# A change to a kernel

A Trainium2 kernel in raw Bass. Each change is traced through the code before it is run; then its result is given, and at the end why.

## The inputs

From the reference program:

~~~python
kernel_name = 'mk_gnn_resnorm_d4_gnn_r32_8f9b25'
~~~

The reference program's inputs, by name, type and shape:

~~~text
x: float32 [50000, 128]
src: int32 [25000]
dst: int32 [25000]
edge_attr_16: float32 [25000, 16]
L0_gnn_W_neigh: float32 [256, 128]
L0_gnn_b_neigh: float32 [128]
L1_gnn_W1: float32 [128, 128]
L1_gnn_W2: float32 [128, 128]
L2_gnn_Wl: float32 [512, 128]
L2_gnn_bl: float32 [512]
L2_gnn_Wr: float32 [512, 128]
L2_gnn_br: float32 [512]
L2_gnn_We: float32 [512, 16]
L2_gnn_att: float32 [4, 128]
L2_gnn_conv_bias: float32 [128]
L2_gnn_g1: float32 [128]
L2_gnn_beta1: float32 [128]
L2_gnn_W1: float32 [256, 128]
L2_gnn_b1: float32 [256]
L2_gnn_W2: float32 [128, 256]
L2_gnn_b2: float32 [128]
L2_gnn_g2: float32 [128]
L2_gnn_beta2: float32 [128]
L3_gnn_W1: float32 [128, 128]
L3_gnn_att_src1: float32 [2, 64]
L3_gnn_att_dst1: float32 [2, 64]
L3_gnn_b1: float32 [128]
L3_gnn_Wsk1: float32 [128, 128]
L3_gnn_bsk1: float32 [128]
L3_gnn_W2: float32 [128, 128]
L3_gnn_att_src2: float32 [2, 64]
L3_gnn_att_dst2: float32 [2, 64]
L3_gnn_b2: float32 [128]
L3_gnn_Wsk2: float32 [128, 128]
L3_gnn_bsk2: float32 [128]
~~~

## The kernel

This version passes the check below. Parts that the changes do not touch are left out, as marked.

~~~python
from contextlib import ExitStack
import numpy as np
import concourse.bass as bass
from concourse import mybir
F32, I32, F16, BF16, U16 = mybir.dt.float32, mybir.dt.int32, mybir.dt.float16, mybir.dt.bfloat16, mybir.dt.uint16
ALU, ACT, AX = mybir.AluOpType, mybir.ActivationFunctionType, mybir.AxisListType
P = 128
D = 128
NODES, EDGES = 50000, 25000
GB = 4
BLOCK = P * GB
SLOT = 6
NB = -(-NODES // BLOCK)
NPAD = NB * BLOCK
GC, SLOTS = 7, 4
TURN = GC * SLOTS
J = TURN * -(-EDGES // (P * TURN))
# ... lines 18 to 24 left out
LOW = 256
HIGH = NPAD // LOW
# ... lines 27 to 33 left out
STEPB = 6
WORDS = STEPB + 2
STEPS = -(-(TILES + J - 1) // (HOTS * STEPB)) * HOTS * STEPB
BATCHES = STEPS // STEPB
# ... lines 38 to 45 left out
assert NPAD % LOW == 0 and HIGH <= LOW and J % TURN == 0
assert NPAD % TILE == 0 and TILES % EV == 0 and TILE_TURN % RING == 0 and LAST_TILES % 4 == 0 and LAST_TILES >= FED and EPAD % TILE == 0 and EQ <= P and J == 2 * EQ and STEPS <= 512
class Phase:
# ... lines 49 to 58 left out
    def sb(self, name, shape, dt=F32):
        return self.stack.enter_context(self.nc.sbuf_tensor(f"{self.name}_{name}", shape, dt))
    def ps(self, name, shape, dt=F32):
        return self.stack.enter_context(self.nc.psum_tensor(f"{self.name}_{name}", shape, dt))
    def sem(self, name):
        s = self.nc.alloc_semaphore(f"{self.name}_{name}")
        self.sems.append(s)
        return s
    def __enter__(self):
        return self
    def __exit__(self, *e):
        if e[0] is None:
# ... lines 71 to 75 left out
def slot_sems(ph, name, slots=SLOT):
# ... lines 77 to 81 left out
def order_sem(ph, name, per_turn=1):
# ... lines 83 to 88 left out
def done(engine, sems, turn, s, per_turn=1):
# ... lines 90 to 93 left out
def free(engine, sems, turn, s, per_turn=1):
    if sems.order:
        assert sems.base == SLOT * per_turn
        engine.wait_ge(sems[s], (turn * SLOT + s + 1) * per_turn)
        return
    assert sems.base == 1
    engine.wait_ge(sems[s], turn * per_turn + 1)
def bank_free(engine, sems, turn, s, per_turn=1, banks=1):
# ... lines 102 to 111 left out
def constants(nc, keep, stack):
    def sb(name, shape, dt=F32):
        return stack.enter_context(nc.sbuf_tensor(name, shape, dt))
    keep.ident, keep.ones = sb("ident", [P, P]), sb("ones", [P, P])
    keep.ident_h, keep.ones_h = sb("ident_h", [P, P], F16), sb("ones_h", [P, P], F16)
    keep.tri_h, keep.iota_h = sb("tri_h", [P, P], F16), sb("iota_h", [P, LOW], F16)
# ... lines 118 to 121 left out
    with Phase(nc, "const") as ph:
        node_i, from_one_i, chunk_i = ph.sb("node_i", [P, TILE], I32), ph.sb("from_one_i", [P, STEPS], I32), ph.sb("chunk_i", [P, 2], I32)
        iota_i, filled, iota_done = ph.sb("iota_i", [P, LOW], I32), ph.sem("filled"), ph.sem("iota_done")
        shaped = ph.sem("shaped")
        with nc.Block() as block:
            @block.gpsimd
            def _(pool):
# ... lines 129 to 131 left out
                pool.iota(iota_i[:, :], [[1, LOW]], base=0, channel_multiplier=0).then_inc(iota_done, 1)
# ... lines 133 to 155 left out
def sort_pass(nc, keep, name, words, digits, high, load, target):
    with Phase(nc, name, freed="written") as ph:
# ... lines 158 to 162 left out
        place = ph.sb("place", [P, SLOTS, GC])
        place_i = ph.sb("place_i", [P, SLOTS, GC], I32)
# ... lines 165 to 181 left out
        placed, go = ph.sem("placed"), ph.sem("go")
        scattered, written = slot_sems(ph, "scattered", SLOTS), slot_sems(ph, "written", SLOTS)
        with nc.Block() as block:
# ... lines 185 to 192 left out
            def _(dve):
# ... lines 194 to 202 left out
                op, by = (ALU.logical_shift_right, LOW.bit_length() - 1) if high else (ALU.bitwise_and, LOW - 1)
# ... lines 204 to 227 left out
                with dve.Fori(0, TURNS) as turn:
                    for s in range(SLOTS):
                        hot(turn, s, digs2_ready, hot2_ready)
                        dve.wait_ge(hot2_ready, turn * SLOTS + s + 1)
                        for k in range(GC):
                            c = s * GC + k
                            dve.wait_ge(run_ready, turn * TURN + c + 1)
                            dve.tensor_tensor_reduce(junk[:, c % 4, :], onehot[:, s, k, :], run_ps[c % 4][:, 0:digits],
                                                     1.0, 0.0, ALU.mult, ALU.add, place[:, s, k:k + 1]).then_inc(ranked, 1)
                        free(dve, written, turn, s)
                        dve.wait_ge(ranked, turn * TURN + (s + 1) * GC + 4)
                        dve.tensor_copy(place_i[:, s, :], place[:, s, :]).then_inc(placed, 1)
                        dve.tensor_copy(pay_s[:, s, :, :], pay[:, bass.ds(turn * TURN + s * GC, GC), :]).then_inc(placed, 1)
# ... lines 241 to 272 left out
            def _(pool):
                with pool.Fori(0, TURNS) as turn:
                    for s in range(SLOTS):
                        pool.wait_ge(placed, turn * (2 * SLOTS) + 2 * s + 2)
                        pool.sem_inc(go, 1)
                        for k in range(GC):
                            pool.indirect_dma_start(
                                out=target, out_offset=bass.IndirectOffsetOnAxis(ap=place_i[:, s, k:k + 1], axis=0),
# ... lines 281 to 283 left out
def load_edges(nc, src, dst, attr):
    def load(block, ph, pay, loaded):
        ends = ph.sb("ends", [P, 2, J], I32)
        ends_in = ph.sem("ends_in")
        n = 16 if attr is not None else 0
        @block.sync
        def _(sp):
            keys = (dst, src) if attr is not None else (src, dst)
            for i, a in enumerate(keys):
                sp.dma_start(ends[:, i, :], a.rearrange("(p j) -> p j", p=P)).then_inc(ends_in, 16)
            if attr is not None:
# ... lines 295 to 318 left out
def edge_tables(nc, keep, name, rows, words, stack, full):
    e = Edges()
    def sb(n, shape, dt=F32):
        return stack.enter_context(nc.sbuf_tensor(f"{name}_{n}", shape, dt))
# ... lines 323 to 339 left out
        ph = more.enter_context(Phase(nc, name + "t"))
        pay, key = ph.sb("pay", [P, J, words]), ph.sb("key", [P, J])
        after, before = ph.sb("after", [P, 1]), ph.sb("before", [P, 1])
# ... lines 343 to 445 left out
class Places:
    def __init__(self, engine, sem, first):
        self.engine, self.sem, self.first, self.n = engine, sem, first, 0
# ... lines 449 to 452 left out
    def wait(self, place):
        self.engine.wait_ge(self.sem, self.first + place)
# ... lines 455 to 464 left out
def attention_sum(nc, keep, name, e, agg, rows, weight, tail):
    groups = J // GC
    with Phase(nc, name) as ph:
        fixed, carry_ps = ph.sb("fixed", [P, ROW]), ph.ps("carry_ps", [P, 512])
        weighed, added, summed = ph.sem("weighed"), ph.sem("added"), ph.sem("summed")
# ... lines 470 to 472 left out
        with nc.Block() as block:
            @block.gpsimd
            def _(pool):
# ... lines 476 to 478 left out
                for g in range(groups):
                    pool.wait_ge(summed, g + 1)
# ... lines 481 to 490 left out
            def _(dve):
                dve.memset(fixed[:, :], 0.0).then_inc(cleared, 1)
                dve.tensor_copy(rows[:, :, D:ROW], tail[:, :, :].rearrange("p w j -> p j w")).then_inc(tailed, 1)
                for g in range(groups):
# ... lines 495 to 507 left out
                    dve.sem_inc(summed, 1)
# ... lines 509 to 512 left out
            def _(pe):
                pe.wait_ge(summed, groups)
                pe.matmul(carry_ps[:, 0:D], e.carry[:, :], rows[:, J - 1, 0:D], start=True, stop=True).then_inc(carried, 1)
def edge_sum(nc, keep, name, e, agg, prepare):
    out_width = agg.shape[1]
    with Phase(nc, name, freed="written") as ph:
# ... lines 519 to 523 left out
        step, summed = ph.sem("step"), ph.sem("summed")
        carried, fix_in, fix_done, fix_out = ph.sem("carried"), ph.sem("fix_in"), ph.sem("fix_done"), ph.sem("fix_out")
        with nc.Block() as block:
# ... lines 527 to 534 left out
            def _(pool):
                bound = pool.to_reg(NPAD - 1)
                pool.wait_ge(cleared, 2)
                for g in range(J // GC):
                    pool.wait_ge(summed, g + 1)
# ... lines 540 to 548 left out
            def _(dve):
# ... lines 550 to 553 left out
                for turn in range(TURNS):
                    count = Places(dve, step, turn * per_turn)
                    for s in range(SLOTS):
# ... lines 557 to 566 left out
                        dve.sem_inc(summed, 1)
                    assert count.n == per_turn
# ... lines 569 to 572 left out
            def _(pe):
                pe.wait_ge(summed, TURNS * SLOTS)
                pe.matmul(carry_ps[:, 0:D], e.carry[:, :], msg[:, SLOTS - 1, GC - 1, 0:D], start=True, stop=True)\
                    .then_inc(carried, 1)
def walk_tables(nc, keep, name, rows, words, stack, kept=None, krel_rows=None):
    e = Edges()
    if krel_rows is not None:
        e.tile_hot = kept.enter_context(nc.sbuf_tensor(f"{name}_tile_hot", [EQ, 2, STEPS], F32))
        e.chunk_hot = kept.enter_context(nc.sbuf_tensor(f"{name}_chunk_hot", [P, len(STEP_BLOCKS), 2, EQ], F32))
    def sb(n, shape, dt=F32):
        return (stack if kept is None else kept).enter_context(nc.sbuf_tensor(f"{name}_{n}", shape, dt))
    e.other_i, e.krel = sb("other_i", [P, J], I32), sb("krel", [P, STEPS])
    e.table, e.close = sb("table", [1, BATCHES, WORDS], I32), sb("close", [1, TILES], I32)
    def lay_out(ph, block, banks, banks_free):
# ... lines 587 to 589 left out
        first, starts, seen = ph.sb("first", [EQ, 2]), ph.sb("starts", [EQ, 2]), ph.sb("seen", [EQ, 2])
        begun, opened = ph.sb("begun", [EQ, 2, STEPS], BF16), ph.sb("opened", [EQ, 2, TILES], BF16)
        chosen, tile_off = ph.sb("chosen", [EQ, 2, STEPS], BF16), ph.sb("tile_off", [P, STEPS])
        chunk_i, tile_i = ph.sb("chunk_i", [1, BATCHES, STEPB], I32), ph.sb("tile_i", [1, BATCHES, STEPB], I32)
        bank_i, four_i = ph.sb("bank_i", [1, BATCHES, STEPB], I32), ph.sb("four_i", [1, BATCHES, STEPB], I32)
        row_i = ph.sb("row_i", [1, BATCHES, STEPB], I32)
# ... lines 596 to 601 left out
        if krel_rows is not None:
# ... lines 603 to 607 left out
        if krel_rows is None:
# ... lines 609 to 612 left out
        def _(act):
            act.wait_ge(turned, 1)
            act.activation(e.other_i[:, :].rearrange("p (q h) -> p h q", h=2), other_ps[:, :, 0:EQ], ACT.Copy)
            if krel_rows is not None:
# ... lines 617 to 624 left out
                    act.dma_start(krel_rows[first:first + n, :], krel_b[0:n, b, :]).then_inc(krel_out, 16)
                act.wait_ge(krel_out, 16 * len(STEP_BLOCKS))
        @block.vector
        def _(dve):
            link = linked(dve, chain)
            dve.wait_ge(loaded, 16)
            link(dve.tensor_copy(key_i[:, :], pay[:, :, 0]))
            link(dve.tensor_scalar(high_i[:, :], key_i[:, :], LOW.bit_length() - 1, None, ALU.logical_shift_right))
            link(dve.tensor_copy(first[:, :], high_i[:, :].rearrange("q (h r) -> q h r", h=2)[:, :, 0]))
            link(dve.memset(first[0:1, 0:1], 0.0))
            link(dve.tensor_tensor(starts[:, :], first[:, :], keep.chunk_no[0:EQ, :], ALU.add))
            link(dve.tensor_scalar(seen[:, :], first[:, :], 1.0, None, ALU.add))
            for h in range(2):
                dve.tensor_scalar(begun[:, h, :], keep.from_one[0:EQ, :], starts[:, h:h + 1], None, ALU.is_ge)\
                    .then_inc(marked, 1)
            for h in range(2):
                dve.tensor_scalar(opened[:, h, :], keep.from_one[0:EQ, 0:TILES], seen[:, h:h + 1], None, ALU.is_ge)\
                    .then_inc(marked, 1)
            link(dve.tensor_scalar(low_i[:, :], key_i[:, :], LOW - 1, None, ALU.bitwise_and))
            dve.tensor_copy(high[:, :], high_i[:, :]).then_inc(marked, 1)
            dve.tensor_copy(low[:, :], low_i[:, :]).then_inc(marked, 1)
            dve.wait_ge(counted, 1)
            for h in range(2):
                dve.tensor_scalar(chosen[:, h, :], begun_ps[0:EQ, 0:STEPS], keep.chunk_no[0:EQ, h:h + 1], None, ALU.is_equal)\
                    .then_inc(picked, 1)
            link(dve.tensor_tensor(tile_off[:, :], begun_ps[:, 0:STEPS], keep.from_one[:, :], ALU.subtract))
            if krel_rows is not None:
                link(dve.tensor_scalar(tile_no[:, :], tile_off[0:EQ, :], -1.0, 1.0, ALU.mult, ALU.add))
                for h in range(2):
                    dve.tensor_scalar(e.tile_hot[:, h, :], tile_no[:, :], keep.chunk_no[0:EQ, h:h + 1], None, ALU.is_equal)
            flat = [a[:, :, :].rearrange("o b k -> o (b k)") for a in (chunk_i, tile_i)]
            link(dve.tensor_scalar(flat[0], begun_ps[0:1, 0:STEPS], -1.0, None, ALU.add))
            link(dve.tensor_scalar(flat[1], tile_off[0:1, :], -1.0, None, ALU.mult))
            link(dve.tensor_scalar(bank_i[:, :, :], tile_i[:, :, :], RING - 1, BANK_BIT, ALU.bitwise_and, ALU.logical_shift_left))
            link(dve.tensor_scalar(four_i[:, :, :], chunk_i[:, :, :], 2, None, ALU.logical_shift_right))
            link(dve.tensor_scalar(row_i[:, :, :], chunk_i[:, :, :], ROW, None, ALU.mult))
            dve.tensor_tensor(e.table[:, :, 0:STEPB], row_i[:, :, :], bank_i[:, :, :], ALU.bitwise_or)
            dve.tensor_scalar(e.table[:, :, STEPB], four_i[:, :, STEPB - 1], 1.0, None, ALU.add)
            dve.tensor_scalar(e.table[:, :, STEPB + 1], tile_i[:, :, STEPB - 1], 1.0, None, ALU.add)
            dve.scalar_tensor_tensor(e.close[:, :], opened_ps[0:1, 0:TILES], float(HOTS * STEPB - 1),
                                     keep.from_one[0:1, 0:TILES], ALU.add, ALU.add)
            dve.wait_ge(keyed, 1)
            link(dve.tensor_tensor(tile_off[:, :], tile_off[:, :], high_ps[:, 0:STEPS], ALU.add))
            link(dve.scalar_tensor_tensor(e.krel[:, :], tile_off[:, :], float(TILE), low_ps[:, 0:STEPS], ALU.mult, ALU.add))
            dve.sem_inc(related, 1)
        @block.tensor
        def _(pe):
            banks_free(pe)
            pe.wait_ge(loaded, 16)
            for h in range(2):
                ins = pe.transpose(other_ps[:, h, 0:EQ], pay[:, h * P:(h + 1) * P, 1], keep.ident[0:EQ, 0:EQ])
            ins.then_inc(turned, 1)
            pe.wait_ge(marked, 6)
            for h in range(2):
                pe.matmul(begun_ps[:, 0:STEPS], keep.ones_b[0:EQ, :], begun[:, h, :], start=h == 0, stop=h == 1)
            for h in range(2):
                ins = pe.matmul(opened_ps[:, 0:TILES], keep.ones_b[0:EQ, :], opened[:, h, :], start=h == 0, stop=h == 1)
            ins.then_inc(counted, 1)
            pe.wait_ge(picked, 2)
            for of, to in ((high, high_ps), (low, low_ps)):
                for h in range(2):
                    ins = pe.matmul(to[:, 0:STEPS], of[:, h * P:(h + 1) * P], chosen[:, h, :], start=h == 0, stop=h == 1)
            ins.then_inc(keyed, 1)
            if krel_rows is not None:
                for b, (first, n) in enumerate(STEP_BLOCKS):
                    for h in range(2):
                        ins = pe.matmul(step_ps[0:n, b, h * EQ:(h + 1) * EQ], chosen[:, h, first:first + n],
                                        keep.ident_b[0:EQ, 0:EQ], start=True, stop=True)
                ins.then_inc(step_turned, 1)
                pe.wait_ge(related, 1)
                for b, (first, n) in enumerate(STEP_BLOCKS):
                    ins = pe.transpose(krel_ps[0:n, b, :], e.krel[:, first:first + n], keep.ident[:, :])
                ins.then_inc(krel_turned, 1)
    if krel_rows is not None:
        return e, lambda block, more, banks, banks_free: lay_out(more.enter_context(Phase(nc, name + "w")), block, banks, banks_free)
    with Phase(nc, name + "w") as ph:
        banks = ph.ps("banks", [P, 8, 512])
        with nc.Block() as block:
            lay_out(ph, block, banks, lambda pe: None)
    return e
# ... lines 705 to 712 stand in the diff
        self.pay = stack.enter_context(nc.sbuf_tensor("by_src_pay", [P, J, WS], F32))
        self.place_i = stack.enter_context(nc.sbuf_tensor("by_src_place_i", [P, J], I32))
    def memory(self, keep, ph, total_ps, before_ps):
        digits = HIGH
        self.keep, self.total_ps, self.before_ps = keep, total_ps, before_ps
        self.edges_in, self.key_i = ph.sb("ends", [P, WS, J], I32), ph.sb("key_i", [P, J], I32)
        self.beside, self.dig = ph.sb("beside", [P, digits + J], BF16), ph.sb("dig", [P, J])
        self.adds, self.found = ph.sb("adds", [P, digits + J]), ph.sb("found", [P, FOUND, digits + J], BF16)
        self.hist, self.hist_h = ph.sb("hist", [P, digits]), ph.sb("hist_h", [P, digits], F16)
        self.one_row, self.total, self.place = ph.sb("one_row", [P, digits]), ph.sb("total", [P, digits]), ph.sb("place", [P, J])
        self.base = self.adds[:, 0:digits]
        self.ends_in, self.loaded, self.chain = (ph.sem(n) for n in ("ends_in", "loaded", "chain"))
# ... lines 725 to 730 stand in the diff
    def keep_ends(self, act):
        act.wait_ge(self.ends_in, 16 * WS)
        for i in range(WS):
            act.activation(self.pay[:, :, i], self.edges_in[:, i, :], ACT.Copy).then_inc(self.loaded, 1)
    def find_digits(self, dve):
        digits, keep = HIGH, self.keep
        self.link = linked(dve, self.chain)
        dve.memset(self.one_row[:, :], 1.0)
        dve.memset(self.adds[:, digits:digits + J], 1.0)
        dve.tensor_copy(self.beside[:, 0:digits], keep.iota_h[:, 0:digits])
        dve.wait_ge(self.ends_in, 16 * WS)
        self.link(dve.tensor_scalar(self.key_i[:, :], self.edges_in[:, 0, :], LOW.bit_length() - 1, None, ALU.logical_shift_right))
        dve.tensor_copy(self.dig[:, :], self.key_i[:, :])
        self.link(dve.tensor_copy(self.beside[:, digits:digits + J], self.key_i[:, :]))
    def count_digits(self, dve):
        for d in range(HIGH):
            if d >= FOUND:
                dve.wait_ge(self.counted, d - FOUND + 1)
            dve.tensor_scalar(self.found[:, d % FOUND, 0:J], self.beside[:, HIGH:HIGH + J], float(d), None, ALU.is_equal, ALU.add,
                              accum_out=self.hist[:, d:d + 1]).then_inc(self.counted, 1)
        dve.wait_ge(self.counted, HIGH)
        dve.tensor_copy(self.hist_h[:, :], self.hist[:, :]).then_inc(self.hist_ready, 1)
    def sum_counts(self, pe):
        digits, keep = HIGH, self.keep
        pe.wait_ge(self.hist_ready, 1)
        pe.matmul(self.total_ps, keep.ones_h[:, :], self.hist_h[:, :], start=True, stop=True)
        pe.matmul(self.before_ps, keep.tri_h[:, :], self.hist_h[:, :], start=True, stop=True).then_inc(self.sums_done, 1)
        pe.wait_ge(self.sums_read, 1)
    def find_base(self, dve):
        dve.wait_ge(self.sums_done, 1)
        self.link(dve.tensor_tensor_scan(self.total[:, :], self.one_row[:, :], self.total_ps, 0.0, ALU.mult, ALU.add))
        self.link(dve.tensor_tensor(self.base, self.total[:, :], self.total_ps, ALU.subtract))
        self.link(dve.tensor_tensor(self.base, self.base, self.before_ps, ALU.add))
        dve.sem_inc(self.sums_read, 1)
    def find_places(self, dve, c):
        for k in range(c, c + FEW):
            if k >= FOUND:
# ... lines 768 to 776 stand in the diff
def walk(nc, keep, name, e, rows, table, summed, out, start, by_source=None):
    width, fetched = out.shape[1], table.shape[1]
    with Phase(nc, name) as ph:
        hot = ph.sb("hot", [P, HOTS, STEPB, TILE])
        ev = ph.sb("ev", [P, EV, 2, width])
        bank = ph.ps("bank", [P, RING * 512])
        got = [ph.sem(f"got{n}") for n in range(7)]
        ready, hot_ready, steps_done = ph.sem("ready"), ph.sem("hot_ready"), ph.sem("steps_done")
        begun, taken, cleared = ph.sem("begun"), ph.sem("taken"), ph.sem("cleared")
        stored = [ph.sem(f"stored{k}") for k in range(EV)]
        start.memory(ph)
        if by_source is not None:
            by_source.memory(keep, ph, bank[:, 0:HIGH], bank[:, 512:512 + HIGH])
        with nc.Block() as block:
            @block.gpsimd
            def _(pool):
                def landed(g):
                    pool.wait_ge(got[g % 7], 64 * (g // 7 + 1))
                    pool.sem_inc(ready, 1)
                for g in range(J // 4):
                    for c in range(4 * g, 4 * g + 4):
                        pool.indirect_dma_start(out=rows[:, c, 0:fetched], out_offset=None, in_=table,
                                                in_offset=bass.IndirectOffsetOnAxis(ap=e.other_i[:, c:c + 1], axis=0))\
                            .then_inc(got[g % 7], 16)
                    if g >= 2:
# ... lines 802 to 807 stand in the diff
                def make_hots(turn, s):
                    dve.wait_ge(steps_done, turn * (HOTS * STEPB) + (s + 1) * STEPB)
                    for k in range(STEPB):
                        ins = dve.tensor_scalar(hot[:, s, k, :], keep.node_of[:, :],
                                                e.krel[:, bass.ds(turn * (HOTS * STEPB) + s * STEPB + k, 1)], None, ALU.is_equal)
                    ins.then_inc(hot_ready, 1)
                if by_source is None:
                    with dve.Fori(0, BATCHES // HOTS) as turn:
                        for s in range(HOTS):
                            make_hots(turn, s)
                    return
                by_source.find_digits(dve)
                by_source.count_digits(dve)
                by_source.find_base(dve)
                for b in range(BATCHES):
# ... lines 823 to 829 stand in the diff
                    by_source.sum_counts(pe)
                for k in range(RING):
                    ins = pe.matmul(bank[:, k * 512:k * 512 + 2 * width], keep.ident_h[:, :],
                                    keep.iota_h[:, 0:1].broadcast_to([P, 2 * width]), start=True, stop=True)
                ins.then_inc(cleared, 1)
                flat, flat_rows = e.table[:, :, :].rearrange("o b w -> o (b w)"), rows[:, :, :].rearrange("p j w -> p (j w)")
                def add_steps(turn, s):
                    why = "walk_tables counts steps, chunks and tiles"
                    word = []
                    for part in range(0, WORDS, HALF_WORDS):
                        word += nc.values_load_multi_w_load_instructions(
                            flat[0:1, bass.ds(turn * (HOTS * WORDS) + s * WORDS + part, HALF_WORDS)],
                            engines=[mybir.EngineType.PE], min_val=0, max_val=(1 << 31) - 1,
                            skip_runtime_bounds_check_because=why)[1]
                    pe.wait_ge(hot_ready, turn * HOTS + s + 1)
                    pe.wait_ge(ready, word[STEPB] & 255)
                    pe.wait_ge(begun, word[STEPB + 1] & 255)
                    for k in range(STEPB):
                        row = nc.s_assert_within(word[k] % (1 << ROW_BITS), 0, (J - 1) * ROW, skip_runtime_bounds_check_because=why)
                        to = nc.s_assert_within(word[k] >> (BANK_BIT - 9), 0, (RING - 1) * 512, skip_runtime_bounds_check_because=why)
                        for h in range(2):
                            ins = pe.matmul(bank[:, bass.ds(to + h * width, summed)], hot[:, s, k, h * P:(h + 1) * P],
                                            flat_rows[:, bass.ds(row, summed)], start=False, stop=False, skip_group_check=True)
                        ins.then_inc(steps_done, 1)
                with pe.Fori(0, BATCHES // HOTS) as turn:
                    for s in range(HOTS):
                        add_steps(turn, s)
            @block.scalar
            def _(act):
                def tile_bank(k):
                    return bank[:, k % RING * 512:k % RING * 512 + 2 * width].rearrange("p (h d) -> p h d", h=2)
                if by_source is not None:
                    by_source.keep_ends(act)
                for k in range(EV):
                    act.sem_inc(stored[k], 16)
                act.sem_inc(taken, 1)
                act.wait_ge(cleared, 1)
                for k in range(RING - 1):
                    start.begin(act, 0, k, tile_bank(k), False).then_inc(begun, 1)
                act.sem_inc(steps_done, HOTS * STEPB)
                def tiles(turn, last):
                    for k in range(LAST_TILES if last else TILE_TURN):
                        if k % 4 == 0:
                            _, v = nc.values_load_multi_w_load_instructions(
                                e.close[0:1, bass.ds(turn * TILE_TURN + k, 4)], engines=[mybir.EngineType.Activation], min_val=0,
                                max_val=(1 << 31) - 1, skip_runtime_bounds_check_because="walk_tables counts steps")
                        act.wait_ge(stored[k % EV], turn * (16 * TILE_TURN // EV) + 16 * (k // EV + 1))
                        act.wait_ge(steps_done, v[k % 4] & 511)
                        start.take(act, k, ev[:, k % EV, :, :], tile_bank(k)).then_inc(taken, 1)
                        act.wait_ge(taken, turn * TILE_TURN + k + 1)
                        start.begin(act, turn, k + RING - 1, tile_bank(k + RING - 1), last).then_inc(begun, 1)
                with act.Fori(0, TILE_TURNS) as turn:
                    tiles(turn, False)
                tiles(TILE_TURNS, True)
            @block.sync
            def _(sp):
                if by_source is not None:
                    by_source.load(sp)
                for k in range(FED):
                    start.load(sp, 0, k)
                def tiles(turn, last):
                    for k in range(LAST_TILES if last else TILE_TURN):
                        sp.wait_ge(taken, turn * TILE_TURN + k + 2)
                        sp.dma_start(tile_rows(out, turn, k), ev[:, k % EV, :, :]).then_inc(stored[k % EV], 16)
                        if not last or k + FED < LAST_TILES:
                            start.load(sp, turn, k + FED)
                with sp.Fori(0, TILE_TURNS) as turn:
                    tiles(turn, False)
                tiles(TILE_TURNS, True)
                for k in range(EV):
                    sp.wait_ge(stored[k], 16 * (TILES // EV + 1))
class FromZero:
    DEGREES = (1.0, 1.0), (11.0 / 9.0, 2.0 / 9.0), (0.0, 1.0), (0.0, 0.0)
    def __init__(self, width):
        self.width = width
    def memory(self, ph):
        self.zeros, self.zeroed = ph.sb("zeros", [P, 2, self.width]), ph.sem("zeroed")
    def prepare(self, dve, rows):
        dve.memset(self.zeros[:, :, 0:D], 0.0).then_inc(self.zeroed, 1)
        for i, (first, each) in enumerate(self.DEGREES):
# ... lines 910 to 1010 left out
def after(engine, sem, turn, place, lag, per_turn):
    n = turn * per_turn + place + 1 - lag
# ... lines 1013 to 1016 left out
        self.engine, self.sem, self.first, self.per_turn, self.n = engine, sem, turn * per_turn, per_turn, 0
# ... lines 1018 to 1024 left out
FULL_TURNS = NB // SLOT
def every_block(sp, load):
# ... lines 1027 to 1030 left out
    for s in range(NB % SLOT):
        load(FULL_TURNS, s, FULL_TURNS + 1)
def last_turn(s):
    return (NB - 1 - s) // SLOT
# ... lines 1035 to 1054 left out
    st(pool.tensor_tensor(shift, mv[:, :, 0], rstd, ALU.mult))
    st.wait()
    pool.tensor_tensor(shift, shift, keep.minus_one[:, :], ALU.mult).then_inc(done, 1)
SHIFT_STEPS = 3
def norm_act(act, r, rstd, shift, out):
    for g in range(GB):
        ins = act.activation(out[:, g, 0:D], r[:, g, :], ACT.Identity, bias=shift[:, g:g + 1], scale=rstd[:, g:g + 1])
    return ins
def norm_apply(dve, r, mv, rstd, out):
    for g in range(GB):
        ins = dve.tensor_scalar(out[:, g, 0:D], r[:, g, :], mv[:, g, 0:1], rstd[:, g:g + 1], ALU.subtract, ALU.mult)
    return ins
def block_rows(a, turn, s):
    blocks = a.rearrange("(b p g) d -> b p g d", p=P, g=GB)
    return blocks[turn * SLOT + s] if isinstance(turn, int) else blocks[bass.ds(turn * SLOT + s, 1)].squeeze(0)
def block_turned(a, turn, s):
    return a[turn * SLOT + s] if isinstance(turn, int) else a[bass.ds(turn * SLOT + s, 1)].squeeze(0)
def pipeline(engine, *stages, per_turn=SLOT, total=NB, written_out=False):
    most = max(lag for lag, _ in stages)
    first = most // per_turn + 1
    def steps(turn, peeled):
        for s in range(per_turn):
            for lag, fn in stages:
                if not peeled or 0 <= turn * per_turn + s - lag < total:
                    fn(turn + (s - lag) // per_turn, (s - lag) % per_turn)
    for turn in range(first):
        steps(turn, True)
    if written_out:
        for turn in range(first, total // per_turn):
            steps(turn, False)
    else:
        with engine.Fori(first, total // per_turn) as turn:
            steps(turn, False)
    for turn in range(total // per_turn, -(-(total + most) // per_turn)):
        steps(turn, True)
def node_sage(nc, keep, x_turned, agg, w, bias, y1, by_source):
    with Phase(nc, "n0", freed="turned added stored y_ready x1_ready inverted sums_ready") as ph:
        wa, wb, b, b_rest = ph.sb("wa", [P, D]), ph.sb("wb", [P, D]), ph.sb("b", [1, D]), ph.sb("b_rest", [1, D])
        bias_part, bias_parts = [ph.sb(f"bias_part{i}", [1, D], BF16) for i in range(3)], ph.sb("bias_parts", [3, GB, D], BF16)
        ag = ph.sb("ag", [P, SLOT, GB, ROW])
        shift, q, rq = ph.sb("shift", [P, SLOT, GB]), ph.sb("q", [P, SLOT, 2, GB]), ph.sb("rq", [P, SLOT, 2, GB])
        meaned, inverted, mean_steps = slot_sems(ph, "meaned"), slot_sems(ph, "inverted"), ph.sem("mean_steps")
        o = ph.sb("o", [P, SLOT, GB, ROW])
        xt, at = ph.sb("xt", [P, SLOT, GB, P]), ph.sb("at", [P, SLOT, GB, P])
        stats, mv, rstd = ph.sb("stats", [P, SLOT, GB, 6]), ph.sb("mv", [P, SLOT, GB, 2]), ph.sb("rstd", [P, SLOT, GB])
        at_ps = [ph.ps(f"at_ps{q}", [P, GB, P]) for q in range(BANKS)]
        y_ps = [ph.ps(f"y_ps{q}", [P, GB, D]) for q in range(YBANKS)]
        w_ready = ph.sem("w_ready")
        chain, parts_split, parts_in = ph.sem("chain"), ph.sem("parts_split"), ph.sem("parts_in")
        weights, added = ph.sem("weights"), slot_sems(ph, "added")
        x_in, ag_in = slot_sems(ph, "x_in"), slot_sems(ph, "ag_in")
        stored = slot_sems(ph, "stored")
        turned, moved, y_ready, x1_ready, steps = (
            slot_sems(ph, "turned"), slot_sems(ph, "moved"), slot_sems(ph, "y_ready"), slot_sems(ph, "x1_ready"), ph.sem("steps"))
        sums_ready, rstd_ready, cleared, norm_step = (
            slot_sems(ph, "sums_ready"), slot_sems(ph, "rstd_ready"), ph.sem("cleared"), ph.sem("norm_step"))
        rooted, root = slot_sems(ph, "rooted"), ph.sb("root", [P, SLOT, GB])
        sorted_in = [ph.sem(f"sorted_in{n}") for n in range(8)]
        with nc.Block() as block:
            @block.sync
            def _(sp):
                sp.dma_start(wa[:, :], w[0:D, :]).then_inc(weights, 16)
                sp.dma_start(wb[:, :], w[D:2 * D, :]).then_inc(weights, 16)
                sp.dma_start(b[:, :], bias.unsqueeze(0)).then_inc(weights, 16)
                sp.wait_ge(parts_split, 1)
                for i in range(3):
                    for g in range(GB):
                        sp.dma_start(bias_parts[i:i + 1, g, :], bias_part[i][:, :]).then_inc(parts_in, 16)
                def load(turn, s, used):
                    sp.wait_ge(turned[s], used)
                    sp.wait_ge(added[s], used)
                    sp.dma_start(ag[:, s], block_rows(agg, turn, s)).then_inc(ag_in[s], 16)
                    sp.wait_ge(y_ready[s], used)
                    sp.dma_start(xt[:, s], block_turned(x_turned, turn, s)).then_inc(x_in[s], 16)
                every_block(sp, load)
            @block.gpsimd
            def _(pool):
                pool.wait_ge(cleared, 1)
                def factor(turn, s):
                    done(pool, ag_in, turn, s, 16)
# ... lines 1135 to 1149 stand in the diff
                pe.wait_ge(w_ready, 1)
                pe.wait_ge(parts_in, 16 * 3 * GB)
                def turn_over(turn, s):
                    done(pe, meaned, turn, s)
                    bank_free(pe, moved, turn, s, 1, BANKS)
                    for g in range(GB):
                        ins = pe.transpose(at_ps[s % BANKS][:, g, :], ag[:, s, g, 0:D], keep.ident[:, :])
                    ins.then_inc(turned[s], 1)
                def product(turn, s):
                    done(pe, x_in, turn, s, 16)
                    done(pe, moved, turn, s)
                    bank_free(pe, x1_ready, turn, s, 1, YBANKS)
                    pe.matmul(y_ps[s % YBANKS][:, :, :], keep.ones_b[0:3, :], bias_parts[:, :, :], start=True, stop=False, skip_group_check=True)
                    for g in range(GB):
                        pe.matmul(y_ps[s % YBANKS][:, g, :], xt[:, s, g, :], wa[:, :], start=False, stop=False, skip_group_check=True)
                        ins = pe.matmul(y_ps[s % YBANKS][:, g, :], at[:, s, g, :], wb[:, :], start=False, stop=g == GB - 1,
                                        skip_group_check=True)
                    ins.then_inc(y_ready[s], 1)
                pipeline(pe, (2, turn_over), (3, product))
            @block.scalar
            def _(act):
                ph.free_slots(act)
                act.wait_ge(cleared, 1)
                def apply(turn, s):
                    done(act, rstd_ready, turn, s)
                    free(act, stored, turn, s, 16)
                    done(act, meaned, turn, s)
                    act.activation(o[:, s, :, D], rq[:, s, 0, :], ACT.Copy)
                    act.activation(o[:, s, :, D + 2], rq[:, s, 0, :], ACT.Copy, scale=81.0).then_inc(inverted[s], 1)
                    norm_act(act, y_ps[s % YBANKS], rstd[:, s], shift[:, s], o[:, s]).then_inc(x1_ready[s], 1)
                def take_root(turn, s):
                    done(act, sums_ready, turn, s)
                    act.activation(root[:, s, :], mv[:, s, :, 1], ACT.Sqrt).then_inc(rooted[s], 1)
                def store(turn, s):
                    done(act, x1_ready, turn, s)
                    done(act, added, turn, s)
                    act.dma_start(block_rows(y1, turn, s), o[:, s]).then_inc(stored[s], 16)
                def move(turn, s):
                    done(act, turned, turn, s)
                    free(act, y_ready, turn, s)
                    act.activation(at[:, s], at_ps[s % BANKS][:, :, :], ACT.Copy).then_inc(moved[s], 1)
                pipeline(act, (2, move), (4, take_root), (5, apply), (5, store))
                for s in range(SLOT):
                    done(act, stored, last_turn(s), s, 16)
            @block.vector
            def _(dve):
                dve.memset(o[:, :, :, :], 0.0).then_inc(cleared, 1)
                dve.wait_ge(cleared, 1)
                link = linked(dve, chain)
                dve.wait_ge(weights, 48)
                link(dve.tensor_tensor(wa[:, :], wa[:, :], keep.ident[:, :], ALU.add))
                split_bf16(dve, link, b[:, :], b_rest[:, :], [p[:, :] for p in bias_part])
                dve.sem_inc(parts_split, 1)
                dve.sem_inc(w_ready, 1)
                def sums(turn, s):
                    st = Steps(dve, steps, turn * SLOT + s, NORM_STEPS + GB)
                    done(dve, y_ready, turn, s)
                    for g in range(GB):
                        ins = dve.bn_stats(stats[:, s, g, :], y_ps[s % YBANKS][:, g, :])
                    st(ins)
                    st.wait()
                    dve.sem_inc(steps, 1)
                    st.n += 1
                    for g in range(GB):
                        st(dve.bn_aggr(mv[:, s, g, :], stats[:, s, g, :]))
                    st.wait()
                    dve.scalar_tensor_tensor(mv[:, s, :, 1], mv[:, s, :, 1], LN_EPS, q[:, s, 0, :], ALU.add, ALU.mult).then_inc(sums_ready[s], 1)
                def mean(turn, s):
                    st = Steps(dve, mean_steps, turn * SLOT + s, 2)
                    done(dve, ag_in, turn, s, 16)
                    free(dve, sums_ready, turn, s)
                    free(dve, inverted, turn, s)
                    st(dve.tensor_scalar(q[:, s], ag[:, s, :, D:ROW:2].rearrange("p g i -> p i g"), 1.0, None, ALU.max))
                    st.wait()
                    st(dve.reciprocal(rq[:, s], q[:, s]))
                    st.wait()
                    dve.tensor_tensor(ag[:, s, :, 0:D], ag[:, s, :, 0:D], rq[:, s, 1, :].unsqueeze(2).broadcast_to([P, GB, D]),
                                      ALU.mult).then_inc(meaned[s], 1)
                def invert(turn, s):
                    st = Steps(dve, norm_step, turn * SLOT + s, 1)
# ... lines 1230 to 1360 left out
def gatv2_weights(nc, keep, stack, w, edges, att):
    g = Keep()
    def sb(name, shape, dt=F32):
        return stack.enter_context(nc.sbuf_tensor(f"gat2_{name}", shape, dt))
    g.wl, g.wr, g.att = sb("wl", [P, HD]), sb("wr", [P, HD]), sb("att", [P, HD])
    g.edge, g.bl_parts = sb("edge", [PARTS_IN, HD], BF16), sb("bl_parts", [3, HD], BF16)
    def lay_out(block, more):
        ph = more.enter_context(Phase(nc, "g2w"))
# ... lines 1369 to 1372 left out
        loaded, chain, summed, edge_in, spread = (ph.sem("loaded"), ph.sem("chain"), ph.sem("summed"), ph.sem("edge_in"),
# ... lines 1374 to 1384 left out
        def rest():
            @block.sync
            def _(sp):
                sp.wait_ge(summed, 1)
# ... lines 1389 to 1397 left out
            def _(dve):
# ... lines 1399 to 1406 left out
                dve.sem_inc(summed, 1)
        return rest
    return g, lay_out
def gatv2_logits(nc, keep, e, g, x, xt, logits, conv_bias, agg):
    with Phase(nc, "lg", freed="turned") as ph:
# ... lines 1412 to 1428 left out
        with nc.Block() as block:
            @block.sync
            def _(sp):
# ... lines 1432 to 1434 left out
                with sp.Fori(0, NB) as b:
                    sp.dma_start(agg.rearrange("(b p g) d -> b p g d", p=P, g=GB)[bass.ds(b, 1)].squeeze(0), no_edges[:, :, :])\
                        .then_inc(begun, 16)
                sp.wait_ge(begun, 16 * NB)
# ... lines 1439 to 1523 left out
def softmax(nc, keep, e, heads, logits, out, name, make_logits=None, top=None, total=None):
    with Phase(nc, name) as ph:
# ... lines 1526 to 1528 left out
        top = top if top is not None else red[:, :, :]
        with nc.Block() as block:
            @block.vector
            def _(dve):
                link = linked(dve, chain)
                if make_logits is not None:
# ... lines 1535 to 1539 left out
                sums = total if total is not None else red[:, :, :]
                key_reduce(dve, link, keep, e, "sum", heads, out, sums, *mem, 2)
                if total is None:
# ... lines 1543 to 1561 left out
def gat_edges(nc, keep, name, e, on_dst, krel_rows, h, a_nodes, a_edges, agg):
    with ExitStack() as stack:
        def sb(n, shape):
            return stack.enter_context(nc.sbuf_tensor(f"{name}_{n}", shape, F32))
        rows, a_dst = sb("rows", [P, J, ROW]), sb("a_dst", [P, GAT_HEADS, J])
        with Phase(nc, name + "g") as ph:
# ... lines 1568 to 1578 left out
            summed, in_order, stored, a_in = (ph.sem(n) for n in ("summed", "in_order", "stored", "a_in"))
            slices = STEPS // SLICE
            with nc.Block() as block:
# ... lines 1582 to 1642 left out
                def _(pe):
# ... lines 1644 to 1673 left out
                    ins.then_inc(summed, 1)
                @block.scalar
                def _(act):
# ... lines 1677 to 1680 left out
                    act.wait_ge(summed, 1)
# ... lines 1682 to 2090 left out
def edge_shares(nc, keep, name, e, on_dst, krel_rows, h, a_nodes, values_edges, shares_edges, rows, share):
# ... lines 2092 to 2096 left out
    with ExitStack() as stack:
        vals = stack.enter_context(nc.sbuf_tensor(f"{name}_vals", [P, values, J], F32))
        with Phase(nc, name + "g") as ph:
# ... lines 2100 to 2111 left out
            summed, in_order, stored, vals_in = (ph.sem(n) for n in ("summed", "in_order", "stored", "vals_in"))
            with nc.Block() as block:
# ... lines 2114 to 2181 left out
                def _(pe):
# ... lines 2183 to 2212 left out
                    for v in range(values - 1, -1, -1):
                        if v == GAT_HEADS - 1:
                            ins.then_inc(summed, 1)
# ... lines 2216 to 2223 left out
                    ins.then_inc(summed, 1)
                @block.scalar
                def _(act):
# ... lines 2227 to 2230 left out
                    for i, first in enumerate((GAT_HEADS, 0)):
                        act.wait_ge(summed, i + 1)
# ... lines 2233 to 2297 left out
def upto(engine, sem, turn, s, lag=0, per_block=1):
# ... lines 2299 to 2305 left out
def walk_last(nc, keep, e, rows, share, s4, h4, out):
    with Phase(nc, "n4") as ph:
# ... lines 2308 to 2322 left out
        def run(engine, *stages):
            pipeline(engine, *stages, per_turn=LAST_TURN, total=NB)
        with nc.Block() as block:
# ... lines 2326 to 2335 left out
            def _(pe):
# ... lines 2337 to 2341 left out
                with pe.Fori(0, BATCHES // HOTS) as turn:
# ... lines 2343 to 2377 left out
            def _(act):
# ... lines 2379 to 2384 left out
                def begin_past(turn, s):
                    if isinstance(turn, int) and turn * LAST_TURN + s >= NB - PAST:
# ... lines 2387 to 2442 left out
def lay_out_sorted(nc, keep, src, dst, attr, target, descents):
    with Phase(nc, "fd") as ph:
# ... lines 2445 to 2449 left out
        loaded, chain, counted, summed, preset = (ph.sem(n) for n in ("loaded", "chain", "counted", "summed", "preset"))
        view = dst.rearrange("(p j) -> p j", p=P)
        with nc.Block() as block, nc.allow_non_contiguous_dma(reason="the first edge of each partition"):
# ... lines 2453 to 2460 left out
            def _(dve):
# ... lines 2462 to 2467 left out
                dve.wait_ge(summed, 1)
                link(dve.tensor_copy(descents[:, :], total_ps[:, :]))
            @block.tensor
            def _(pe):
                pe.wait_ge(counted, 1)
                pe.matmul(total_ps[:, :], keep.ones[:, :], count[:, :], start=True, stop=True).then_inc(summed, 1)
# ... lines 2474 to 2486 left out
def gnn(nc, x, x_turned, src, dst, attr, sage, gcn, gat2, gat, out):
# ... lines 2488 to 2497 left out
    with ExitStack() as stack:
# ... lines 2499 to 2503 left out
        with nc.If(unsorted > 0):
            sort_pass(nc, keep, "d1", WD, LOW, False, load_edges(nc, src, dst, attr), by_dst[0])
            sort_pass(nc, keep, "d2", WD, HIGH, True, load_sorted(by_dst[0]), by_dst[1])
        to_dst, lay_out_edges = edge_tables(nc, keep, "e", by_dst[1], WD, stack, True)
        with ExitStack() as walk_stack:
# ... lines 2509 to 2514 left out
            with ExitStack() as source_stack:
                by_source = BySource(nc, source_stack, src, dst, by_src)
                with nc.sbuf_tensor("x_rows", [P, J, ROW], F32) as rows:
                    walk(nc, keep, "e0", on_dst, rows, x, ROW, agg_dst, FromZero(ROW), by_source)
                node_sage(nc, keep, x_turned, agg_dst, sage["W"], sage["b"], y1, by_source)
            on_src = walk_tables(nc, keep, "s", by_src, WS, walk_stack)
            with nc.sbuf_tensor("y_rows", [P, J, ROW], F32) as rows:
# ... lines 2522 to 2531 left out
        with nc.sbuf_tensor("h_rows", [P, J, ROW], F32) as rows, nc.sbuf_tensor("share", [P, GAT_HEADS, J], F32) as share:
            edge_shares(nc, keep, "e4", to_dst, on_dst, krel_rows, h4, a4, values_edges, shares_edges, rows, share)
            walk_last(nc, keep, on_dst, rows, share, s4, h4, out)
def kernel(**inputs):
# ... lines 2536 to 2550 left out
    x, x_turned = take("x", rows), take("x_turned", rows.reshape(NB, P, GB, D).transpose(0, 3, 2, 1))
# ... lines 2552 to 2563 left out
~~~

## The check

Each version is built for the chip and then run in the instruction-level simulator with its race detector on. The run must end, and the outputs must be finite and agree with the reference within bounds. A version can fail by a data race, a semaphore race, a deadlock, NaN or inf, wrong values, a read of memory that it has not written, or a refusal by the build. The simulator fills memory that was never written with NaN and refuses most reads of bytes that still belong to an earlier tile.

## Change 1, to the kernel above

~~~diff
--- before.py
+++ after.py
@@ -705,8 +705,9 @@
 def tile_rows(a, turn, k):
     return a.rearrange("(b p h) d -> b p h d", p=P, h=2)[bass.ds(turn * TILE_TURN + k, 1)].squeeze(0)
 FEW, FOUND = 4, 4
+EARLY = 48
 PLACES_FROM = 2
-assert HIGH <= LOW and J % FEW == 0 and PLACES_FROM + J // FEW <= BATCHES
+assert EARLY % 8 == 0 and 2 * (J - EARLY) // 3 + 1 <= NB + 1 and HIGH <= LOW and J % FEW == 0 and PLACES_FROM + J // FEW <= BATCHES
 class BySource:
     def __init__(self, nc, stack, src, dst, target):
         self.ends, self.target = (src, dst), target
@@ -725,6 +726,7 @@
         self.hist_ready, self.sums_done, self.sums_read, self.placed = (
             ph.sem(n) for n in ("hist_ready", "sums_done", "sums_read", "placed"))
         self.counted, self.summed = ph.sem("counted"), ph.sem("summed")
+        self.put = [ph.sem(f"put{n}") for n in range(8)]
     def load(self, sp):
         for i, a in enumerate(self.ends):
             sp.dma_start(self.edges_in[:, i, :], a.rearrange("(p j) -> p j", p=P)).then_inc(self.ends_in, 16)
@@ -768,9 +770,18 @@
                 dve.wait_ge(self.summed, k - FOUND + 1)
             dve.scalar_tensor_tensor(self.found[:, k % FOUND, 0:HIGH + k], self.beside[:, 0:HIGH + k], self.dig[:, k:k + 1],
                                      self.adds[:, 0:HIGH + k], ALU.is_equal, ALU.mult, accum_out=self.place[:, k:k + 1])                .then_inc(self.summed, 1)
-    def keep_places(self, dve):
-        dve.wait_ge(self.summed, J)
-        dve.tensor_copy(self.place_i[:, :], self.place[:, :]).then_inc(self.placed, 1)
+        if c + FEW in (EARLY, J):
+            first = 0 if c + FEW == EARLY else EARLY
+            dve.wait_ge(self.summed, c + FEW)
+            dve.tensor_copy(self.place_i[:, first:c + FEW], self.place[:, first:c + FEW]).then_inc(self.placed, 1)
+    def scatter_early(self, pool):
+        pool.wait_ge(self.placed, 1)
+        for c in range(EARLY):
+            if c >= 8:
+                pool.wait_ge(self.put[c % 8], 16 * (c // 8))
+            self.scatter(pool, c, self.put[c % 8])
+        for n in range(8):
+            pool.wait_ge(self.put[n], 16 * EARLY // 8)
     def scatter(self, pool, c, landed):
         return pool.indirect_dma_start(out=self.target, out_offset=bass.IndirectOffsetOnAxis(ap=self.place_i[:, c:c + 1], axis=0),
                                        in_=self.pay[:, c, :], in_offset=None).then_inc(landed, 16)
@@ -802,6 +813,8 @@
                         landed(g - 2)
                 landed(J // 4 - 2)
                 landed(J // 4 - 1)
+                if by_source is not None:
+                    by_source.scatter_early(pool)
             @block.vector
             def _(dve):
                 start.prepare(dve, rows)
@@ -823,7 +836,6 @@
                     make_hots(b // HOTS, b % HOTS)
                     if 0 <= b - PLACES_FROM < J // FEW:
                         by_source.find_places(dve, (b - PLACES_FROM) * FEW)
-                by_source.keep_places(dve)
             @block.tensor
             def _(pe):
                 if by_source is not None:
@@ -1135,15 +1147,14 @@
                     free(pool, stored, turn, s, 16)
                     pool.tensor_tensor(o[:, s, :, D + 1], ag[:, s, :, D + 1], ag[:, s, :, D], ALU.mult).then_inc(added[s], 1)
                 def sort(turn, s):
-                    for i in range(2):
-                        k = (turn * SLOT + s) * 2 + i
-                        c = k
-                        if k >= 8 and c - 8 < J:
+                    n = turn * SLOT + s
+                    for k in range(3 * n // 2, 3 * (n + 1) // 2):
+                        if 8 <= k < J - EARLY + 8:
                             pool.wait_ge(sorted_in[k % 8], 16 * (k // 8))
-                        if c < J:
-                            by_source.scatter(pool, c, sorted_in[k % 8])
+                        if k < J - EARLY:
+                            by_source.scatter(pool, EARLY + k, sorted_in[k % 8])
                 pipeline(pool, (2, factor), (0, sort), written_out=True)
-                for k in range(NB * 2, J + 8):
+                for k in range(3 * NB // 2, J - EARLY + 8):
                     pool.wait_ge(sorted_in[k % 8], 16 * (k // 8))
             @block.tensor
             def _(pe):
~~~

### Trace

1. The hunks in order.
 - Constants: `EARLY = 48` and a longer assert.
 - `BySource.memory`: eight semaphores `put0..put7`.
 - `find_places` / `keep_places`: the copy `place` → `place_i` is split at column 48, each part incrementing `placed`; `keep_places` goes; `scatter_early` is new on the Pool queue.
 - `walk`, gpsimd: `scatter_early(pool)` after the last `landed`.
 - `walk`, vector: the call of `keep_places` goes.
 - `node_sage`, gpsimd: `sort` runs over `range(3 * n // 2, 3 * (n + 1) // 2)` and scatters column `EARLY + k`; the tail waits start at `3 * NB // 2` and stop at `J - EARLY + 8`. Semaphores `sorted_in[0..7]`, buffers `pay`, `place_i`, DRAM `by_src`.

2. Constants. BLOCK = 128 * 4 = 512; NB = ceil(50000 / 512) = 98. TURN = 28, P * TURN = 3584, ceil(25000 / 3584) = 7, so J = 196. HIGH = 50176 / 256 = 196. The assert: 48 % 8 = 0; 2 * 148 // 3 + 1 = 98 + 1 = 99, and NB + 1 = 99, so it holds. J % 4 = 0, and J // FEW = 49. The build passes this line if BATCHES is at least 51. STEPS is at least TILES + J - 1, above 391 with 256-node tiles, so BATCHES is about 66.

3. The split copy. `find_places` is called with c = 0, 4, ..., 192, from b = 2 to b = 50. At c = 44 (b = 13), c + FEW = 48: after `dve.wait_ge(self.summed, 48)`, columns 0:48 are copied and `placed` becomes 1. At c = 192 (b = 50), c + FEW = 196: after a wait for 196, columns 48:196 are copied and `placed` becomes 2. Each k increments `summed` once, so both waits are met by earlier DVE work. A place k depends only on `beside[:, 0:HIGH + k]`, `dig[:, k]` and `adds`, so the first 48 are final at b = 13. All 196 columns of `place_i` are written, under that name.

4. Does `pay` have an unordered reader now? The writer is `act.activation(self.pay[:, :, i], ...).then_inc(self.loaded, 1)`, and no printed line waits on `loaded`. The new reader waits `placed >= 1`. The chain has to be indirect. ACT issues `keep_ends`, then `start.begin(...).then_inc(begun, 1)`. PE waits `begun` at the last tile of a batch plus one, hence at least 1, and its matmuls increment `steps_done`. DVE before the copy at b = 13 runs `make_hots(13)`, which waits `steps_done` for 14 * 6 = 84. ACT grants only HOTS * 6 of that in advance; for any HOTS below 14 at least one PE step is required. HOTS stands in a left-out line, though 14 slots would already cost 86016 bytes per partition beside the rows. The Trainium skill's PSUM page calls the ScalarE queue strict FIFO and says engine-attached updates fire on completion, so a completed `begin` comes after the two earlier activations. The read of `pay` is ordered through ACT, PE, DVE and Pool.

5. Do early scatters race with the second copy to `place_i`? The DMAs read columns 0..47, the later copy writes 48..195: disjoint bytes in each partition. All early scatters are awaited before the block ends.

6. `scatter_early` counts. c = 8 waits `put[0] >= 16`, met by c = 0. c = 24 waits `put[0] >= 48`, met by c = 0, 8, 16. c = 47 waits `put[7] >= 80`, met by c = 7, 15, 23, 31, 39. The final waits are 16 * 48 // 8 = 96; each semaphore gets six scatters, 96. Only one DMA per semaphore is in flight, as the DMA page of the Trainium skill asks. This closes.

7. Can Pool's wait on `placed` block the walk? PE needs `ready`, which Pool has raised for all J // 4 = 49 groups before `scatter_early`. DVE needs `steps_done`, from PE and ACT; neither waits on Pool afterwards. No cycle here. Removing the `keep_places` call leaves no wait behind it, since step 3 covers the last columns.

8. `sort` in `node_sage`. `pipeline(pool, (2, factor), (0, sort), written_out=True)`: most = 2, first = 1; turn 0 peeled, turns 1..15 plain, then turn 16 peeled (-(-100 // 6) = 17). For lag 0 the peeled guard is `0 <= turn * per_turn + s - lag < total`, so in turn 16 only n = 96 and 97 run. Thus n takes 0..97 once each.
 - n = 0: range(0, 1), k = 0, column 48.
 - n = 1: range(1, 3), k = 1, 2.
 - n = 49: range(73, 75), k = 73, 74; waits `sorted_in[1] >= 144`, met by k = 1, 9, ..., 65 (nine).
 - n = 96: range(144, 145), k = 144.
 - n = 97: 291 // 2 = 145 and 294 // 2 = 147, k = 145, 146.
 The last k is 146.

9. Is every remaining column sent? J - EARLY = 148 needs k = 0..147. k = 147, column 195, would need a 99th block, and the assert lets 99 through because it compares with NB + 1. Column 195 is never scattered, so 128 rows of `by_src` stay unwritten by this pass.

10. The tail: `for k in range(3 * NB // 2, J - EARLY + 8)` is range(147, 156), with waits only and no scatter.
 - k = 147: `sorted_in[3] >= 288`; scatters 3, 11, ..., 139 are 18, giving 288. Met.
 - k = 148..151: semaphores 4..7 at 288, 18 scatters each (last 140..143). Met.
 - k = 152, 153, 154: semaphores 0, 1, 2 at 304, 19 scatters each (last 144, 145, 146). Met.
 - k = 155: `sorted_in[3] >= 16 * 19 = 304`. The 19th scatter on it would be k = 147, which is never issued. The semaphore stops at 288.
 No other printed line increments `sorted_in`: `scatter(pool, EARLY + k, sorted_in[k % 8])` is its only producer. Pool waits for ever at the end of its block.

11. Weighing. The new early read of `pay` is ordered, the `put` counts close, and the walk has no cycle. The missing column would also give a bad `by_src`, but `walk_tables` on it comes after `node_sage`, whose Pool queue never finishes. The unmet wait for 304 is certain on every schedule and is met first. The forecast is a hang in `node_sage`.

Verdict before the run: it deadlocks (chance of passing: 3 in 100).

### Result

The version deadlocked.

~~~text
DeadlockException: Deadlock detected!
simulate(): machine quiescent with 5 timeline(s) still parked — deadlock:
  The program has branches, so an instruction said to be still to come may never run.
  Core 0: PL is stuck at I-8211 (UnconditionalBranch): n0_sorted_in3 (Sem190) is 288 and must be >= 304. Everything found on this core that adds to it has run; PL I-7059 (DMACopy, kernel.py:786) is the last in program order.
  Core 0: PE is stuck at I-8218 (EventSemaphore, just after kernel.py:1176): barrier_Pool_Activation_PE_DVE_SP_release (Sem97) is 0 and must be >= 1. PL I-8225 (EventSemaphore, just before kernel.py:71) would add 4, but comes 3 instructions after I-8211, where PL is stuck; 32 more instructions would add to it.
  Core 0: ACT is stuck at I-8216 (EventSemaphore): barrier_Pool_Activation_PE_DVE_SP_release (Sem97) is 0 and must be >= 1. PL I-8225 (EventSemaphore, just before kernel.py:71) would add 4, but comes 3 instructions after I-8211, where PL is stuck; 32 more instructions would add to it.
  Core 0: DVE is stuck at I-8220 (EventSemaphore, just after kernel.py:1244): barrier_Pool_Activation_PE_DVE_SP_release (Sem97) is 0 and must be >= 1. PL I-8225 (EventSemaphore, just before kernel.py:71) would add 4, but comes 3 instructions after I-8211, where PL is stuck; 32 more instructions would add to it.
  ... the rest is left out
~~~

## Trying a fix

Steps 9 and 10 found it: `n0_sorted_in3` stands at 288 against 304, the wait at `k = 155`, because the scatter of `k = 147` is never issued. A repair must issue column 195. The tail loop already visits 147, so it serves, and `EARLY` stays 48.

~~~diff
--- before.py
+++ after.py
@@ -1157,4 +1157,6 @@
                 for k in range(3 * NB // 2, J - EARLY + 8):
                     pool.wait_ge(sorted_in[k % 8], 16 * (k // 8))
+                    if k < J - EARLY:
+                        by_source.scatter(pool, EARLY + k, sorted_in[k % 8])
             @block.tensor
             def _(pe):
~~~

At `k = 147` Pool waits for 288, which 18 scatters supply, then sends column 195. The wait at `k = 155` then gets its 304, and all 148 late columns are sent once. `sorted_in[3]` still has one DMA in flight. The `place_i` columns were copied in the previous block. What remains is a fault that the hang hid; the risk is small. Chance of passing: 90 in 100.

The patched version passed the check.

The run confirms that Pool now leaves `node_sage` and that the early reads of `pay` bring no reported race; it was not run on a chip. The patch cures the fault: it issues the missing DMA and leaves each wait as it was. Column 195 goes out after Pool's own part of the pipeline, while other engines may still be working on the last blocks. The assert's `NB + 1` still counts a block that `pipeline` does not run; the tail now takes that share.

## Why change 1 failed

The deciding rule is arithmetic in the code: a wait for more than all the increments that the program can make never passes, whatever the schedule, so a chip would hang too (not run). Before the change `sort` sent two columns per block, and 2 * 98 = 196 is exactly J, so a tail that only waits was enough. At one and a half per block, 98 blocks send 147, and the tail has to send what is left.

The trace in hindsight. The forecast of the hang was right. Steps 8 to 10 decided it, and the message confirms the semaphore and both values. Step 2's BATCHES estimate and step 4's ordering of `pay` rested partly on left-out lines (TILES, HOTS). The patched version's pass, with the race detector on, agrees with step 4.

To carry over. When a fixed number of DMAs is spread over blocks, compute the last index issued and compare it with the count needed and with the highest value the tail waits for, and test the guarding assert at the chosen constant.
